# A change to a kernel

A Trainium2 kernel in raw Bass. Each change is traced through the code before it is run; then its result is given, and at the end why.

## The inputs

From the reference program:

~~~python
kernel_name = 'mk_adj_resnorm_d1_adj_r2_350559'
_drawn_inputs = setup_inputs
def setup_inputs(seed: int=0):
    np.random.seed(seed)
    _w = jnp.asarray
    def _rec_inputs():
        import jax
        import jax.numpy as jnp
        _gk = jax.random.key(seed)
        x = -0.006082 + 1.001 * jax.random.normal(jax.random.fold_in(_gk, 1), (32, 256, 64), jnp.float32)
        _a = jax.random.bernoulli(jax.random.fold_in(_gk, 2), 0.0078125, (32, 256, 256))
        _a = jnp.logical_or(_a, jnp.swapaxes(_a, -1, -2))
        _a = jnp.logical_or(_a, jnp.eye(256, dtype=bool))
        _af = _a.astype(jnp.float32)
        _af = _af * jax.random.uniform(jax.random.fold_in(_gk, 3), (32, 256, 256), jnp.float32, 0.05, 4.42607)
        adj = _af
        return (x, adj)
    x, adj = _rec_inputs()
    def _L0_gnn_setup():
        import jax, jax.numpy as jnp
        import numpy as np
        key = jax.random.key(seed)
        ks = jax.random.split(key, 6)
        B, N, F, H, O = (2, 256, 64, 192, 64)
        x = jax.random.normal(ks[0], (B, N, F), dtype=jnp.float32)
        adj = jax.random.normal(ks[1], (B, N, N), dtype=jnp.float32)
        W1 = jax.random.normal(ks[2], (2 * F, H), dtype=jnp.float32) * (1.0 / np.sqrt(2 * F))
        b1 = jax.random.normal(ks[3], (H,), dtype=jnp.float32) * 0.02
        W2 = jax.random.normal(ks[4], (H, O), dtype=jnp.float32) * (1.0 / np.sqrt(H))
        b2 = jax.random.normal(ks[5], (O,), dtype=jnp.float32) * 0.02
        return {'x': x, 'adj': adj, 'W1': W1, 'b1': b1, 'W2': W2, 'b2': b2}
    _L0_gnn_all = _L0_gnn_setup()
    _L0_gnn_in = {k: v for k, v in _L0_gnn_all.items() if k in ('W1', 'b1', 'W2', 'b2')}
    del _L0_gnn_all
    return {'x': x, 'adj': adj, 'L0_gnn_W1': _L0_gnn_in['W1'], 'L0_gnn_b1': _L0_gnn_in['b1'], 'L0_gnn_W2': _L0_gnn_in['W2'], 'L0_gnn_b2': _L0_gnn_in['b2']}
def setup_inputs(seed=0):
    import zlib
    import numpy as np
    out = dict(_drawn_inputs(seed))
    spreads = {}
    factors = {'L0_gnn_b1': 3.735}
    for name, (base, spread) in spreads.items():
        noise = np.random.default_rng([zlib.crc32(name.encode()), seed]).standard_normal(out[name].shape)
        drawn = base * np.exp(spread * noise) if base else spread * noise
        out[name] = jnp.asarray(drawn.astype(out[name].dtype))
    for name, factor in factors.items():
        out[name] = (out[name] * factor).astype(out[name].dtype)
    return out
~~~

## The kernel

This version passes the check below. Parts that the changes do not touch are left out, as marked.

~~~python
from contextlib import ExitStack
import numpy as np
import concourse.bass as bass
from concourse import mybir
ALU = mybir.AluOpType
ACT = mybir.ActivationFunctionType
F32 = mybir.dt.float32
BF16 = mybir.dt.bfloat16
F16 = mybir.dt.float16
I32 = mybir.dt.int32
AX = mybir.AxisListType
GRAPHS, N, F, H, O = 32, 256, 64, 192, 64
EPS = 1e-5
P = 128
NT = N // P
# ... lines 16 to 21 stand in the diff
START = [sum(CAPS[:s]) for s in range(len(CAPS))]
COLS = sum(CAPS)
BIG_SLOTS = len(CAPS) - NSMALL
def slots_given(rank):
    return sum(c > rank for c in CAPS)
UNITS = [
# ... lines 28 to 39 left out
NU = len(UNITS)
BANKS = 3
# ... lines 42 to 50 left out
NHOT = BIG_SLOTS + 1
GENERAL_STEPS = 7
CONSTS = {}
def constants():
    p = np.arange(P)[:, None]
    node = np.arange(TILES * P)[None, :] % N
# ... lines 57 to 64 stand in the diff
            np.repeat(MARK + BIG_SLOTS + np.arange(NSMALL), SMALL)[None, :], (P, NSMALL * SMALL)),
        marks=np.broadcast_to(MARK + np.arange(N)[None, :], (P, N)),
# ... lines 67 to 72 left out
    return np.ascontiguousarray(np.concatenate(list(parts.values()), axis=1).astype(np.float32))
class Pair:
    def __init__(self, i, offset, general=False):
        base = PAIRS if general else 0
        self.n = 2 * i + (offset + base)
        self.half = i + (offset + base) // 2
        self.side = offset % 2
        self.data = 2 * i + offset
        self.general = general
        self.i, self.offset = i, offset
    def follows(self, k):
        return not isinstance(self.n, int) or self.n >= k
    def next(self):
        return Pair(self.i, self.offset + 1, self.general)
    def prev(self):
        return Pair(self.i, self.offset - 1, self.general)
def build(nc, x, xT, adj, w1, b1, w2, b2, consts, out):
# ... lines 90 to 93 left out
    with ExitStack() as ctx:
        def sb(name, shape, dt=F32):
            return ctx.enter_context(nc.sbuf_tensor(name, shape, dt))
        def bank(name):
            return ctx.enter_context(nc.psum_tensor(name, [P, 512], F32))
        def sem(name):
            return ctx.enter_context(nc.semaphore(name))
        def both(name, shape, dt=F32):
            return [sb(f"{name}{s}", shape, dt) for s in range(2)]
        cst = sb("cst", [P, consts.shape[1]])
        def const(name):
# ... lines 105 to 111 stand in the diff
        ones = sb("ones", [P, P], BF16)
        small_marks = sb("small_marks", [P, NSMALL * SMALL], F16)
        w1a = sb("w1a", [F, H])
        w1b = sb("w1b", [F, H])
        w1ab = sb("w1ab", [F, H])
        w1n = sb("w1n", [F, H])
        b1m = sb("b1m", [P, 1])
# ... lines 119 to 154 stand in the diff
        st = both("st", [P, N])
        NTMP = 3
# ... lines 157 to 168 left out
        bx0, bx1, bx2, bx3 = (bank(f"bx{i}") for i in range(4))
        by = bank("by")
# ... lines 171 to 182 stand in the diff
        maskT_ready = sem("maskT_ready")
        maskT_copied = sem("maskT_copied")
# ... lines 185 to 200 stand in the diff
        shifted = sem("shifted")
        clamped, reduced = sem("clamped"), sem("reduced")
        added = sem("added")
        permT_ready, permT_copied = sem("permT_ready"), sem("permT_copied")
        y_ready, y_copied = sem("y_ready"), sem("y_copied")
        z_ready, z_added = sem("z_ready"), sem("z_added")
# ... lines 207 to 213 left out
        def general_loop(eng, body, after=None):
# ... lines 215 to 225 left out
        def _(eng):
            eng.dma_start(cst[:, :], consts[:, :]).then_inc(consts_loaded, 16)
            def load_adj(pair):
                if not pair.general and pair.follows(2):
                    eng.wait_ge(masks_ready, pair.n - 1)
                eng.dma_start(adj_sb[pair.side][:, :, :], adj_v[pair.data]).then_inc(adj_loaded[pair.side], 16)
            def load_xT(pair):
                if not pair.general and pair.follows(2):
                    eng.wait_ge(v_ready, 2 * (pair.n - 1))
# ... lines 235 to 251 stand in the diff
            load_x(Pair(0, 0))
            eng.dma_start(w1a[:, :], w1[0:F, :]).then_inc(weights_loaded, 16)
            eng.dma_start(w1b[:, :], w1[F:2 * F, :]).then_inc(weights_loaded, 16)
            for half in range(2):
                rows = slice(half * HT, half * HT + HT)
                eng.dma_start(b1t[rows, :], b1[P:H].rearrange("(h one) -> h one", one=1)).then_inc(weights_loaded, 16)
# ... lines 258 to 274 stand in the diff
            def general(pair):
# ... lines 276 to 284 left out
        def _(eng):
            def split_x(pair):
# ... lines 287 to 289 left out
                eng.tensor_tensor(xr[:, :, :], x_sb[pair.side][:, :, :], xh[:, :, :],
                                  ALU.subtract).then_inc(xr_ready, 1)
# ... lines 292 to 322 stand in the diff
            with eng.Fori(1, PAIRS // 2) as i:
                prepare(Pair(i, 0))
                prepare(Pair(i, 1))
            eng.wait_ge(over_added, PAIRS + 1)
            eng.tensor_copy(over_int[:, :], over_sum[:, :]).then_inc(over_all, 1)
            general_loop(eng, prepare)
# ... lines 329 to 339 stand in the diff
                    eng.wait_ge(xs_ready, pair.n)
                eng.copy(xh[:, :, :], x_sb[pair.side][:, :, :]).then_inc(xh_ready, 1)
            def middle_x(pair):
                eng.wait_ge(xr_ready, pair.n + 1)
                eng.copy(xm[:, :, :], xr[:, :, :]).then_inc(xm_ready, 1)
# ... lines 345 to 351 left out
            def copy_slots(pair):
                if not pair.general and pair.follows(1):
                    eng.wait_ge(hot_ready, NHOT * pair.n)
                for g, b in enumerate((bx0, bx1)):
# ... lines 356 to 371 stand in the diff
                    eng.wait_ge(u_ready, 2 * pair.n)
                eng.copy(xs[:, :], bx2[0:F, :]).then_inc(xs_copied, 1)
            def copy_u(pair):
                if not pair.general and pair.follows(2):
# ... lines 376 to 385 stand in the diff
                    eng.wait_ge(gathered, NU * (pair.n - 1))
# ... lines 387 to 396 stand in the diff
                    eng.wait_ge(z_ready, pair.n)
                eng.copy(permT[:, :, :].rearrange("p t n -> p (t n)"), bx3[:, :].bitcast(BF16)).then_inc(permT_copied, 1)
            def copy_y(pair):
                eng.wait_ge(y_ready, pair.n + 1)
                if pair.follows(1):
                    eng.wait_ge(z_ready, pair.n)
                eng.copy(y_sb[:, :, :].rearrange("p t o -> p (t o)"), by[:, 0:TILES * O]).then_inc(y_copied, 1)
            def deviation(pair):
                eng.wait_ge(moments_ready, 5 * (pair.n + 1))
                if pair.follows(1):
                    eng.wait_ge(rstd_ready, pair.n)
# ... lines 408 to 434 stand in the diff
            with eng.Fori(1, PAIRS // 2 - 1) as i:
                body(Pair(i, 0))
# ... lines 437 to 440 left out
            def general(pair):
                body(pair.prev(), finish=False)
                body(pair.next(), prepare=False)
            general_loop(eng, general)
# ... lines 445 to 453 stand in the diff
                    eng.matmul(bx0[:, c * P:c * P + P], deg16[pair.side][:, c:c + 1].to_broadcast([P, P]),
                               ident[:, :], start=True, stop=False)
                    last = eng.matmul(bx0[:, c * P:c * P + P], ones[0:1, :], tie_row[0:1, c * P:c * P + P],
                                      start=False, stop=True)
# ... lines 458 to 465 stand in the diff
                            last = eng.matmul(b[:, k * N:k * N + N], mask[pair.side][:, g * NT + t, k * P:k * P + P],
                                              perm[pair.side][:, g * NT + t, :], start=(t == 0), stop=(t == NT - 1))
                    last.then_inc(maskT_ready, 1)
# ... lines 469 to 492 left out
            def sort_x(pair):
                eng.wait_ge(xl_ready, pair.n + 1)
                eng.wait_ge(maskT_copied, 2 * pair.n + 2)
                steps = [(t, part) for t in range(NT) for part in (xh, xm, xl)]
                for g in range(2):
                    for s, (t, part) in enumerate(steps):
                        last = eng.matmul(bx2[0:F, g * N:g * N + N], part[:, g * NT + t, :],
                                          perm[pair.side][:, g * NT + t, :], start=(s == 0),
                                          stop=(s == len(steps) - 1))
                last.then_inc(xs_ready, 1)
            def hidden_u(pair):
                eng.wait_ge(xs_copied, pair.n + 1)
                eng.wait_ge(slots_copied, 2 * pair.n + 2)
                eng.matmul(bx0[:, :], w1ab[:, 0:P], xs[:, :], start=True, stop=True).then_inc(u_ready, 1)
                for g in range(2):
                    last = eng.matmul(bx1[g * HT:g * HT + HT, 0:N], w1ab[:, P:H], xs[:, g * N:g * N + N],
                                      start=True, stop=True, skip_group_check=True)
# ... lines 510 to 517 stand in the diff
                                      w1n[0:F, :], start=True, stop=True)
                last.then_inc(v_ready, 1)
# ... lines 520 to 526 stand in the diff
                        for t in range(NT):
                            at = (g * NT + r) * N + t * P
                            last = eng.transpose(to[:, at:at + P], perm[pair.side][:, g * NT + t, r * P:r * P + P],
                                                 ident[:, :])
                last.then_inc(permT_ready, 1)
            def project(pair):
                if pair.general:
# ... lines 534 to 550 stand in the diff
                eng.wait_ge(permT_copied, pair.n + 1)
                for g in range(2):
                    for t in range(NT):
                        at = TILES * O + (g * NT + t) * O
                        for r in range(NT):
                            last = eng.matmul(by[:, at:at + O], permT[:, g * NT + r, t * P:t * P + P],
# ... lines 557 to 563 stand in the diff
                            last = eng.matmul(b[:, g * n:g * n + n], part[side][:, g * NT + k, 0:P],
                                              selection(g * NT + k), start=(s == 0), stop=(s == len(steps) - 1))
                else:
                    for s, (k, part) in enumerate(steps):
                        for g in range(2):
                            last = eng.matmul(b[g * HT:g * HT + HT, 0:n], part[side][:, g * NT + k, P:H],
# ... lines 570 to 572 left out
            def gather(pair, unit):
                tile, s0, s1, _ = UNITS[unit]
                c0, n = unit_cols(unit)
                if unit == 0:
                    eng.wait_ge(vl_ready, 2 * (pair.n + 1))
                eng.wait_ge(hot_ready, NHOT * pair.n + min(s1, NHOT))
                if unit >= BANKS:
                    eng.wait_ge(shifted, NSHIFT * pair.n + SHIFTS_BEFORE[unit - BANKS + 1])
                else:
                    before_it = max(u for u in range(NU) if u % BANKS == unit)
                    if pair.follows(1):
                        eng.wait_ge(shifted, NSHIFT * (pair.n - 1) + SHIFTS_BEFORE[before_it + 1])
# ... lines 585 to 627 stand in the diff
            body(Pair(0, 1))
# ... lines 629 to 650 left out
        def _(eng):
            eng.memset(over_sum[:, :], 0.0).then_inc(over_added, 1)
            for half in range(2):
# ... lines 654 to 688 stand in the diff
                if pair.follows(2):
                    eng.wait_ge(y_ready, pair.n - 1)
                side = pair.side
                if pair.general:
                    eng.memset(sm[side][:, :, :], 0.0).then_inc(sums_started, 2)
                    eng.memset(st[side][:, :], 0.0).then_inc(sums_started, 1)
                    return
                eng.scalar_tensor_tensor(out=sm[side][:, :, :].rearrange("p g r -> p (g r)"),
                                         in0=um[side][:, :, :].rearrange("p g r -> p (g r)"), scalar=0.0,
                                         in1=bx3[:, :], op0=ALU.max, op1=ALU.mult).then_inc(sums_started, 1)
                for g in range(2):
                    rows = slice(g * HT, g * HT + HT)
                    eng.scalar_tensor_tensor(out=st[side][rows, :], in0=ut[side][rows, :], scalar=0.0,
                                             in1=bx3[rows, g * N:g * N + N], op0=ALU.max,
# ... lines 703 to 714 stand in the diff
                    if pair.follows(2):
                        eng.wait_ge(gathered, NU * (pair.n - 1))
# ... lines 717 to 739 left out
            def shift(pair, unit):
                tile = UNITS[unit][0]
                side = pair.side
                eng.wait_ge(gathered, NU * pair.n + unit + 1)
                b, to = ring[unit % BANKS], tmp[unit % NTMP]
                for first, slots in UNITS[unit][3]:
                    cap = CAPS[first]
                    if tile == "main":
                        u = um[side][:, :, 0:cap].unsqueeze(2).broadcast_to([P, 2, slots, cap])
                    else:
                        u = ut[side][:, 0:cap].unsqueeze(1).broadcast_to([P, slots, cap])
                    eng.tensor_tensor(views(pair, unit, (first, slots), to), views(pair, unit, (first, slots), b),
                                      u, ALU.add).then_inc(shifted, 1)
            def add(pair, unit):
# ... lines 754 to 761 left out
                for first, slots in UNITS[unit][3]:
# ... lines 763 to 780 left out
                    else:
                        part, to = small_sum[:, 0, :], sums[:, 0:SMALL]
# ... lines 783 to 787 left out
                    eng.tensor_tensor(to, to, part, ALU.add).then_inc(added, 1)
                    done += 1
# ... lines 790 to 798 stand in the diff
                eng.wait_ge(stats_ready, TILES * (pair.n + 1))
                eng.tensor_tensor(apart[:, :], stats[:, :, 1], stats[:, :, 4], ALU.subtract).then_inc(moments_ready, 1)
                eng.tensor_tensor(within[:, :], stats[:, :, 2], stats[:, :, 5], ALU.add).then_inc(moments_ready, 1)
# ... lines 802 to 808 left out
            def scale(pair):
# ... lines 810 to 815 left out
                for c in range(TILES):
                    last = eng.tensor_scalar(o_sb[side][:, c, :], z[:, c, :], mean[:, c:c + 1], rstd[:, c:c + 1],
                                             ALU.subtract, ALU.mult)
# ... lines 819 to 828 stand in the diff
                new = pair.next()
                old = pair.prev()
                shift(pair, 0)
                if prepare:
# ... lines 833 to 874 stand in the diff
            body(Pair(0, 1))
# ... lines 876 to 938 left out
~~~

## The check

Each version is built for the chip and then run in the instruction-level simulator with its race detector on. The run must end, and the outputs must be finite and agree with the reference within bounds. A version can fail by a data race, a semaphore race, a deadlock, NaN or inf, wrong values, a read of memory that it has not written, or a refusal by the build. The simulator fills memory that was never written with NaN and refuses most reads of bytes that still belong to an earlier tile.

## Change 1, to the kernel above

~~~diff
--- before.py
+++ after.py
@@ -16,6 +16,11 @@
 PAIRS = GRAPHS // 2
 HT = H - P
 TILES = 2 * NT
+X_CHUNKS = 4
+TOP = 13
+LEAST_BOUND = 2.0 ** -80
+EXPONENT = 0x7F800000
+BIAS, MANTISSA = 127, 23
 MARK = 2 * N
 SMALL, NSMALL = 16, 8
 CAPS = [256, 256, 256, 224, 184, 128, 88, 48, 48] + [SMALL] * NSMALL
@@ -57,8 +62,9 @@
     parts = dict(
         ident=np.eye(P),
         iota=np.broadcast_to(np.arange(N)[None, :], (P, N)),
+        signs=np.broadcast_to(2 * np.arange(N)[None, :] - (N - 1), (P, N)),
         tie_row=np.broadcast_to((N - 1 - node) / N, (P, 2 * N)),
-        tie_col=(N - 1 - (np.arange(TILES)[None, :] % NT * P + p)) / N,
+        neg_tie_col=-(N - 1 - (np.arange(TILES)[None, :] % NT * P + p)) / N,
         neg_given=np.broadcast_to([-slots_given(r) for r in range(N)] * 2, (P, 2 * N)),
         before=(p < np.arange(P)[None, :]) + MARK * np.eye(P),
         small_marks=np.broadcast_to(
@@ -105,7 +111,7 @@
             at, n = CONSTS[name]
             return cst[:, at:at + n]
         ident = sb("ident", [P, P], BF16)
-        iota = sb("iota", [P, N], BF16)
+        signs = sb("signs", [P, N], BF16)
         tie_row = sb("tie_row", [P, 2 * N], BF16)
         neg_given = sb("neg_given", [P, 2 * N], BF16)
         before = sb("before", [P, P], BF16)
@@ -119,36 +125,50 @@
         b1t = sb("b1t", [P, 1])
         w2m = sb("w2m", [P, O])
         w2t = sb("w2t", [P, 2, O])
-        b2r = sb("b2r", [1, O])
+        b2b = sb("b2b", [P, O])
+        ones32 = sb("ones32", [P, P])
+        x_all = sb("x_all", [P, X_CHUNKS, GRAPHS * N * F // P // X_CHUNKS])
+        x_max = sb("x_max", [P, X_CHUNKS])
+        x_max1 = sb("x_max1", [P, 1])
+        x_top = sb("x_top", [1, 1])
+        w_abs = sb("w_abs", [F, H])
+        w_top = sb("w_top", [P, 1])
+        bound = sb("bound", [P, 1])
+        bound1 = sb("bound1", [P, 1])
+        power = sb("power", [P, 1], I32)
+        up_bits = sb("up_bits", [P, 1], I32)
+        down = sb("down", [P, 1])
+        w1s = sb("w1s", [F, H])
+        b1ms, b1ts = sb("b1ms", [P, 1]), sb("b1ts", [P, 1])
+        w2ms, w2ts = sb("w2ms", [P, O]), sb("w2ts", [P, 2, O])
         adj_sb = both("adj_sb", [P, TILES, N])
         x_sb = both("x_sb", [P, TILES, F])
         xT_sb = both("xT_sb", [F, 2 * N])
         mask = both("mask", [P, TILES, N], BF16)
         deg = both("deg", [P, TILES])
         deg16 = both("deg16", [P, TILES], BF16)
-        key = sb("key", [P, TILES])
+        neg_key = sb("neg_key", [P, TILES])
         rank = sb("rank", [P, TILES])
         junk = sb("junk", [P, TILES, N], BF16)
+        junk2 = sb("junk2", [P, TILES, N], BF16)
         perm = both("perm", [P, TILES, N], BF16)
         permT = sb("permT", [P, TILES, N])
         maskT = sb("maskT", [P, TILES, N], BF16)
         slotT = sb("slotT", [P, TILES, N], F16)
         hot = both("hot", [P, TILES, COLS], BF16)
-        excess = sb("excess", [1, 2 * N])
         excess_junk = sb("excess_junk", [1, 2 * N])
         over = sb("over", [1, 1])
         over_sum = sb("over_sum", [1, 1])
         over_int = sb("over_int", [1, 1], I32)
-        deg_row = both("deg_row", [1, 2 * N])
+        xb = both("xb", [P, TILES, F])
+        db = sb("db", [P, TILES, F])
         xh = sb("xh", [P, TILES, F], BF16)
         xm = sb("xm", [P, TILES, F], BF16)
         xl = sb("xl", [P, TILES, F], BF16)
         xr = sb("xr", [P, TILES, F])
         xs = sb("xs", [F, 2 * N])
-        vr = sb("vr", [P, TILES, H])
-        vh = both("vh", [P, TILES, H], BF16)
-        vm = both("vm", [P, TILES, H], BF16)
-        vl = both("vl", [P, TILES, H], BF16)
+        vh = both("vh", [P, TILES, H], F16)
+        vl = both("vl", [P, TILES, H], F16)
         um = both("um", [P, 2, N])
         ut = both("ut", [P, N])
         sm = both("sm", [P, 2, N])
@@ -171,12 +191,16 @@
         ring = [bank(f"ring{i}") for i in range(BANKS)]
         consts_loaded, weights_loaded = sem("consts_loaded"), sem("weights_loaded")
         consts_ready, weights_ready = sem("consts_ready"), sem("weights_ready")
+        x_all_loaded = [sem(f"x_all_loaded{c}") for c in range(X_CHUNKS)]
+        scale_step = sem("scale_step")
+        w_sums_ready, x_turned, x_top_spread = sem("w_sums_ready"), sem("x_turned"), sem("x_top_spread")
         adj_loaded = [sem(f"adj_loaded{s}") for s in range(2)]
         x_loaded = [sem(f"x_loaded{s}") for s in range(2)]
         xT_loaded = [sem(f"xT_loaded{s}") for s in range(2)]
         stored = [sem(f"stored{s}") for s in range(2)]
         masks_ready = sem("masks_ready")
         degrees_ready = sem("degrees_ready")
+        degrees_copied = sem("degrees_copied")
         keys_ready = sem("keys_ready")
         ranks_ready = sem("ranks_ready")
         perm_ready = sem("perm_ready")
@@ -185,16 +209,15 @@
         slots_ready = sem("slots_ready")
         slots_copied = sem("slots_copied")
         excess_ready = sem("excess_ready")
-        excess_copied = sem("excess_copied")
         over_ready = sem("over_ready")
         over_added = sem("over_added")
-        deg_row_ready = sem("deg_row_ready")
+        db_ready, xb_ready = sem("db_ready"), sem("xb_ready")
         xh_ready, xr_ready = sem("xh_ready"), sem("xr_ready")
         xm_ready, xl_ready = sem("xm_ready"), sem("xl_ready")
         xs_ready, xs_copied = sem("xs_ready"), sem("xs_copied")
         u_ready, u_copied = sem("u_ready"), sem("u_copied")
         v_ready, vh_ready = sem("v_ready"), sem("vh_ready")
-        vr_ready, vm_ready, vl_ready = sem("vr_ready"), sem("vm_ready"), sem("vl_ready")
+        vl_ready = sem("vl_ready")
         sums_started = sem("sums_started")
         hot_ready = sem("hot_ready")
         gathered = sem("gathered")
@@ -235,17 +258,16 @@
                 eng.dma_start(xT_sb[pair.side][:, :], xT_v[pair.data]).then_inc(xT_loaded[pair.side], 16)
             def load_x(pair):
                 if not pair.general and pair.follows(2):
-                    eng.wait_ge(z_added, pair.n - 1)
+                    eng.wait_ge(xb_ready, pair.n - 1)
                 eng.dma_start(x_sb[pair.side][:, :, :], x_v[pair.data]).then_inc(x_loaded[pair.side], 16)
             def store(pair):
                 eng.wait_ge(normed, pair.n + 1)
                 eng.dma_start(out_v[pair.data], o_sb[pair.side][:, :, :]).then_inc(stored[pair.side], 16)
-            def body(pair, first=False, ahead=2):
-                if ahead == 2:
+            def body(pair, first=False, ahead=True):
+                if ahead:
                     load_adj(pair.next().next())
                     load_xT(pair.next().next())
-                if ahead >= 1:
-                    load_x(pair.next())
+                    load_x(pair.next().next())
                 if not first:
                     store(pair.prev())
             load_adj(Pair(0, 0))
@@ -258,17 +280,22 @@
                 eng.dma_start(w2t[rows, half, :], w2[P:H, :]).then_inc(weights_loaded, 16)
             eng.dma_start(b1m[:, :], b1[0:P].rearrange("(h one) -> h one", one=1)).then_inc(weights_loaded, 16)
             eng.dma_start(w2m[:, :], w2[0:P, :]).then_inc(weights_loaded, 16)
-            eng.dma_start(b2r[:, :], b2.rearrange("(one o) -> one o", one=1)).then_inc(weights_loaded, 16)
+            eng.dma_start(b2b[:, :], b2.rearrange("(one o) -> one o", one=1).broadcast_to([P, O])
+                          ).then_inc(weights_loaded, 16)
+            x_all_v = x.rearrange("g n f -> (g n f)").rearrange("(p c m) -> p c m", p=P, c=X_CHUNKS)
+            for c in range(X_CHUNKS):
+                eng.dma_start(x_all[:, c, :], x_all_v[:, c, :]).then_inc(x_all_loaded[c], 16)
             load_xT(Pair(0, 0))
             load_adj(Pair(0, 1))
             load_xT(Pair(0, 1))
+            load_x(Pair(0, 1))
             body(Pair(0, 0), first=True)
             body(Pair(0, 1))
             with eng.Fori(1, (PAIRS - 2) // 2) as i:
                 body(Pair(i, 0))
                 body(Pair(i, 1))
-            body(Pair(0, PAIRS - 2), ahead=1)
-            body(Pair(0, PAIRS - 1), ahead=0)
+            body(Pair(0, PAIRS - 2), ahead=False)
+            body(Pair(0, PAIRS - 1), ahead=False)
             store(Pair(0, PAIRS - 1))
             for side in range(2):
                 eng.wait_ge(stored[side], 16 * (PAIRS // 2))
@@ -292,31 +319,25 @@
                 eng.wait_ge(xm_ready, pair.n + 1)
                 eng.wait_ge(xr_ready, pair.n + 1)
                 eng.tensor_tensor(xl[:, :, :], xr[:, :, :], xm[:, :, :], ALU.subtract).then_inc(xl_ready, 1)
-            def row_of_degrees(pair):
-                eng.wait_ge(excess_copied, pair.n + 1)
+            def residual(pair):
+                eng.wait_ge(degrees_ready, TILES * (pair.n + 1))
+                eng.tensor_tensor(db[:, :, :], deg[pair.side][:, :].unsqueeze(2).broadcast_to([P, TILES, F]),
+                                  b2b[:, :].unsqueeze(1).broadcast_to([P, TILES, F]), ALU.mult).then_inc(db_ready, 1)
+                eng.wait_ge(db_ready, pair.n + 1)
                 if pair.follows(2):
-                    eng.wait_ge(y_ready, pair.n - 1)
-                if pair.general:
-                    eng.tensor_tensor(deg_row[pair.side][:, :], excess[:, :],
-                                      ones[0:1, 0:1].to_broadcast([1, 2 * N]), ALU.mult).then_inc(deg_row_ready, 1)
-                    return
-                eng.tensor_tensor(deg_row[pair.side][:, :], excess[:, :], neg_given[0:1, :],
-                                  ALU.subtract).then_inc(deg_row_ready, 1)
+                    eng.wait_ge(z_added, pair.n - 1)
+                eng.tensor_tensor(xb[pair.side][:, :, :], db[:, :, :], x_sb[pair.side][:, :, :],
+                                  ALU.add).then_inc(xb_ready, 1)
+            def count_over(pair):
                 eng.wait_ge(over_ready, pair.n + 1)
                 eng.wait_ge(over_added, pair.n + 1)
                 eng.tensor_tensor(over_sum[:, :], over_sum[:, :], over[:, :], ALU.add).then_inc(over_added, 1)
-            def split_v(pair, g):
-                eng.wait_ge(vm_ready, 2 * pair.n + g + 1)
-                if not pair.general and pair.follows(2):
-                    eng.wait_ge(gathered, NU * (pair.n - 1))
-                c = slice(g * NT, g * NT + NT)
-                eng.tensor_tensor(vl[pair.side][:, c, :], vr[:, c, :], vm[pair.side][:, c, :],
-                                  ALU.subtract).then_inc(vl_ready, 1)
             def prepare(pair):
                 split_x(pair)
-                row_of_degrees(pair)
-                split_v(pair, 0)
-                split_v(pair, 1)
+                residual(pair)
+                if not pair.general:
+                    count_over(pair)
+            eng.wait_ge(weights_loaded, 16 * 9)
             eng.wait_ge(consts_ready, 7)
             prepare(Pair(0, 0))
             prepare(Pair(0, 1))
@@ -329,11 +350,25 @@
         @block.scalar
         def _(eng):
             eng.wait_ge(consts_loaded, 16)
-            for to, name in ((ident, "ident"), (iota, "iota"), (tie_row, "tie_row"), (neg_given, "neg_given"),
+            for to, name in ((ident, "ident"), (signs, "signs"), (tie_row, "tie_row"), (neg_given, "neg_given"),
                              (before, "before"), (small_marks, "small_marks")):
                 eng.copy(to[:, :], const(name)).then_inc(consts_ready, 1)
-            eng.wait_ge(weights_loaded, 16 * 9)
-            eng.mul(w1n[:, :], w1b[:, :], -1.0).then_inc(weights_ready, 1)
+            def degrees(pair):
+                eng.wait_ge(masks_ready, pair.n + 1)
+                if pair.follows(2):
+                    eng.wait_ge(xb_ready, pair.n - 1)
+                for c in range(TILES):
+                    eng.activation(junk[:, c, :], mask[pair.side][:, c, :], ACT.Copy,
+                                   accum_out=deg[pair.side][:, c:c + 1]).then_inc(degrees_ready, 1)
+            def ranks(pair):
+                eng.wait_ge(keys_ready, pair.n + 1)
+                if pair.follows(1):
+                    eng.wait_ge(perm_ready, pair.n)
+                for c in range(TILES):
+                    g = c // NT
+                    last = eng.activation(junk2[:, c, :], bx0[:, g * N:g * N + N], ACT.Sign,
+                                          bias=neg_key[:, c:c + 1], accum_out=rank[:, c:c + 1])
+                last.then_inc(ranks_ready, 1)
             def high_x(pair):
                 eng.wait_ge(x_loaded[pair.side], 16 * (pair.half + 1))
                 if pair.follows(1):
@@ -356,16 +391,10 @@
                     eng.wait_ge(slots_ready, 2 * pair.n + g + 1)
                     eng.copy(slotT[:, g * NT:g * NT + NT, :].rearrange("p t r -> p (t r)"),
                              b[:, :]).then_inc(slots_copied, 1)
-            def copy_excess(pair):
+            def look_over(pair):
                 eng.wait_ge(excess_ready, pair.n + 1)
-                if pair.follows(1):
-                    eng.wait_ge(deg_row_ready, pair.n)
-                eng.copy(excess[:, :], bx3[0:1, :]).then_inc(excess_copied, 1)
-                if not pair.general:
-                    eng.wait_ge(excess_copied, pair.n + 1)
-                    eng.wait_ge(over_added, pair.n + 1)
-                    eng.activation(excess_junk[:, :], excess[:, :], ACT.Relu,
-                                   accum_out=over[:, :]).then_inc(over_ready, 1)
+                eng.wait_ge(over_added, pair.n + 1)
+                eng.activation(excess_junk[:, :], bx3[0:1, :], ACT.Relu, accum_out=over[:, :]).then_inc(over_ready, 1)
             def copy_xs(pair):
                 eng.wait_ge(xs_ready, pair.n + 1)
                 if pair.follows(1):
@@ -376,10 +405,10 @@
                     eng.wait_ge(shifted, NSHIFT * (pair.n - 1))
                 eng.wait_ge(u_ready, 2 * pair.n + 1)
                 eng.activation(um[pair.side][:, :, :].rearrange("p g r -> p (g r)"), bx0[:, :], ACT.Identity,
-                               bias=b1m[:, 0:1]).then_inc(u_copied, 1)
+                               bias=b1ms[:, 0:1]).then_inc(u_copied, 1)
                 eng.wait_ge(u_ready, 2 * pair.n + 2)
                 eng.activation(ut[pair.side][:, :], bx1[:, 0:N], ACT.Identity,
-                               bias=b1t[:, 0:1]).then_inc(u_copied, 1)
+                               bias=b1ts[:, 0:1]).then_inc(u_copied, 1)
             def high_v(pair, g):
                 eng.wait_ge(v_ready, 2 * pair.n + g + 1)
                 if not pair.general and pair.follows(2):
@@ -387,10 +416,6 @@
                 b = (bx2, bx1)[g]
                 eng.copy(vh[pair.side][:, g * NT:g * NT + NT, :].rearrange("p t h -> p (t h)"),
                          b[:, 0:NT * H]).then_inc(vh_ready, 1)
-            def middle_v(pair, g):
-                eng.wait_ge(vr_ready, 2 * pair.n + g + 1)
-                eng.copy(vm[pair.side][:, g * NT:g * NT + NT, :],
-                         vr[:, g * NT:g * NT + NT, :]).then_inc(vm_ready, 1)
             def copy_permT(pair):
                 eng.wait_ge(permT_ready, pair.n + 1)
                 if pair.follows(1):
@@ -408,27 +433,28 @@
                 eng.activation(std[:, :], spread[:, :], ACT.Sqrt, scale=1.0 / O,
                                bias=const("eps")).then_inc(std_ready, 1)
             def body(pair, prepare=True, finish=True):
-                if prepare:
-                    new = pair.next()
+                new, old = pair.next(), pair.prev()
                 if finish:
-                    old = pair.prev()
                     copy_permT(old)
+                if prepare:
+                    high_v(new, 0)
+                    high_v(new, 1)
+                    high_x(new)
+                    degrees(new)
+                    middle_x(new)
+                if finish:
                     copy_y(old)
                 if prepare:
-                    high_x(new)
-                    middle_x(new)
+                    ranks(new)
                     copy_maskT(new)
                 if finish:
                     deviation(old)
                 if prepare:
-                    copy_excess(new)
                     copy_slots(new)
+                    if not pair.general:
+                        look_over(new)
                     copy_xs(new)
                     copy_u(new)
-                    high_v(new, 0)
-                    high_v(new, 1)
-                    middle_v(new, 0)
-                    middle_v(new, 1)
             body(Pair(0, -1), finish=False)
             body(Pair(0, 0), finish=False)
             body(Pair(0, 1))
@@ -445,9 +471,14 @@
         @block.tensor
         def _(eng):
             eng.wait_ge(consts_ready, 7)
-            eng.wait_ge(weights_ready, 4)
+            eng.wait_ge(scale_step, X_CHUNKS + 1)
+            eng.matmul(ring[0][:, 0:H], ones32[0:F, :], w_abs[:, :], start=True, stop=True).then_inc(w_sums_ready, 1)
+            eng.wait_ge(scale_step, X_CHUNKS + 2)
+            eng.matmul(ring[1][0:1, 0:P], x_max1[:, :], const("ident"), start=True, stop=True).then_inc(x_turned, 1)
+            eng.wait_ge(scale_step, X_CHUNKS + 4)
+            eng.matmul(ring[2][:, 0:1], ones32[0:1, :], x_top[:, :], start=True, stop=True).then_inc(x_top_spread, 1)
             def keys(pair):
-                eng.wait_ge(degrees_ready, 2 * (pair.n + 1))
+                eng.wait_ge(degrees_copied, 2 * (pair.n + 1))
                 if pair.follows(1):
                     eng.wait_ge(u_copied, 2 * pair.n)
                 for c in range(TILES):
@@ -458,8 +489,7 @@
                 last.then_inc(keys_ready, 1)
             def turn_masks(pair):
                 eng.wait_ge(perm_ready, pair.n + 1)
-                if pair.follows(1):
-                    eng.wait_ge(vr_ready, 2 * pair.n)
+                eng.wait_ge(vl_ready, 2 * (pair.n + 1))
                 for g, b in enumerate((bx1, bx2)):
                     for k in range(NT):
                         for t in range(NT):
@@ -510,8 +540,10 @@
                 last.then_inc(u_ready, 1)
             def hidden_v(pair, g):
                 eng.wait_ge(xT_loaded[pair.side], 16 * (pair.half + 1))
-                if g == 1:
-                    eng.wait_ge(u_copied, 2 * pair.n + 2)
+                if not pair.follows(1):
+                    eng.wait_ge(weights_ready, 9)
+                if pair.follows(1):
+                    eng.wait_ge(u_copied, 2 * pair.n)
                 b = (bx2, bx1)[g]
                 for t in range(NT):
                     last = eng.matmul(b[:, t * H:t * H + H], xT_sb[pair.side][:, (g * NT + t) * P:(g * NT + t + 1) * P],
@@ -520,7 +552,8 @@
             def turn_perm(pair, next_started=True):
                 eng.wait_ge(perm_ready, pair.n + 1)
                 eng.wait_ge(sums_started, 3 * (pair.n + (2 if next_started else 1)))
-                eng.wait_ge(excess_copied, pair.n + (2 if next_started else 1))
+                if not pair.general:
+                    eng.wait_ge(over_ready, pair.n + (2 if next_started else 1))
                 to = bx3[:, :].bitcast(BF16)
                 for g in range(2):
                     for r in range(NT):
@@ -534,17 +567,14 @@
                     eng.wait_ge(general_step, (pair.data + 1) * (N * GENERAL_STEPS))
                 else:
                     eng.wait_ge(added, NADD * (pair.n + 1))
-                eng.wait_ge(deg_row_ready, pair.n + 1)
                 if pair.follows(1):
                     eng.wait_ge(z_added, pair.n)
                 for g in range(2):
                     for r in range(NT):
                         to = by[:, (g * NT + r) * O:(g * NT + r + 1) * O]
                         cols = slice(r * P, r * P + P)
-                        eng.matmul(to, sm[pair.side][:, g, cols], w2m[:, :], start=True, stop=False)
-                        eng.matmul(to, st[pair.side][:, cols], w2t[:, g, :], start=False, stop=False)
-                        last = eng.matmul(to, deg_row[pair.side][0:1, g * N + r * P:g * N + r * P + P], b2r[:, :],
-                                          start=False, stop=True)
+                        eng.matmul(to, sm[pair.side][:, g, cols], w2ms[:, :], start=True, stop=False)
+                        last = eng.matmul(to, st[pair.side][:, cols], w2ts[:, g, :], start=False, stop=True)
                 last.then_inc(y_ready, 1)
             def unsort_y(pair):
                 eng.wait_ge(y_copied, pair.n + 1)
@@ -557,7 +587,7 @@
                                               y_sb[:, g * NT + r, :], start=(r == 0), stop=(r == NT - 1))
                 last.then_inc(z_ready, 1)
             def gather_into(side, b, tile, selection, n):
-                steps = [(k, part) for k in range(NT) for part in (vh, vm, vl)]
+                steps = [(k, part) for k in range(NT) for part in (vh, vl)]
                 if tile == "main":
                     for g in range(2):
                         for s, (k, part) in enumerate(steps):
@@ -585,43 +615,45 @@
                 b = ring[unit % BANKS]
                 gather_into(pair.side, b, tile, lambda c: hot[pair.side][:, c, c0:c0 + n], n).then_inc(gathered, 1)
             def prepare_all(pair):
+                hidden_v(pair, 0)
+                hidden_v(pair, 1)
                 keys(pair)
                 turn_masks(pair)
                 excesses(pair)
+                sort_x(pair)
                 number_slots(pair)
-                sort_x(pair)
                 hidden_u(pair)
-                hidden_v(pair, 0)
-                hidden_v(pair, 1)
             def body(pair, prepare=True, finish=True):
                 new = pair.next()
                 old = pair.prev()
                 gather(pair, 0)
+                if finish:
+                    turn_perm(old)
+                if prepare:
+                    hidden_v(new, 0)
+                    hidden_v(new, 1)
                 gather(pair, 1)
                 if finish:
-                    turn_perm(old)
                     project(old)
+                gather(pair, 2)
                 if prepare:
                     keys(new)
-                gather(pair, 2)
                 gather(pair, 3)
                 if finish:
                     unsort_y(old)
+                gather(pair, 4)
                 if prepare:
                     turn_masks(new)
                     excesses(new)
-                gather(pair, 4)
-                if prepare:
+                gather(pair, 5)
+                if prepare:
+                    sort_x(new)
                     number_slots(new)
-                    sort_x(new)
-                gather(pair, 5)
+                gather(pair, 6)
+                gather(pair, 7)
                 if prepare:
                     hidden_u(new)
-                    hidden_v(new, 0)
-                gather(pair, 6)
-                if prepare:
-                    hidden_v(new, 1)
-                for unit in range(7, NU):
+                for unit in range(8, NU):
                     gather(pair, unit)
             prepare_all(Pair(0, 0))
             body(Pair(0, 0), finish=False)
@@ -654,35 +686,68 @@
                 other = slice((1 - half) * HT, (2 - half) * HT)
                 eng.memset(w2t[other, half, :], 0.0).then_inc(weights_ready, 1)
             eng.memset(ones[:, :], 1.0).then_inc(consts_ready, 1)
-            eng.wait_ge(weights_loaded, 16 * 9)
-            eng.tensor_tensor(w1ab[:, :], w1a[:, :], w1b[:, :], ALU.add).then_inc(weights_ready, 1)
+            eng.memset(ones32[:, :], 1.0).then_inc(weights_ready, 1)
             eng.wait_ge(consts_ready, 7)
             def masks(pair):
                 eng.wait_ge(adj_loaded[pair.side], 16 * (pair.half + 1))
                 if pair.follows(2):
                     eng.wait_ge(excess_ready, pair.n - 1)
-                for c in range(TILES):
-                    last = eng.tensor_scalar(mask[pair.side][:, c, :], adj_sb[pair.side][:, c, :], 0.0, None,
-                                             ALU.is_gt, ALU.add, accum_out=deg[pair.side][:, c:c + 1])
-                last.then_inc(masks_ready, 1)
-                eng.wait_ge(masks_ready, pair.n + 1)
-                eng.tensor_copy(deg16[pair.side][:, :], deg[pair.side][:, :]).then_inc(degrees_ready, 1)
-                eng.tensor_tensor(key[:, :], deg[pair.side][:, :], const("tie_col"),
-                                  ALU.add).then_inc(degrees_ready, 1)
-            def ranks(pair):
-                eng.wait_ge(keys_ready, pair.n + 1)
-                for c in range(TILES):
-                    g = c // NT
-                    last = eng.tensor_scalar(junk[:, c, :], bx0[:, g * N:g * N + N], key[:, c:c + 1], None,
-                                             ALU.is_gt, ALU.add, accum_out=rank[:, c:c + 1])
-                last.then_inc(ranks_ready, 1)
+                eng.tensor_scalar(mask[pair.side][:, :, :], adj_sb[pair.side][:, :, :], 0.0, None,
+                                  ALU.is_gt).then_inc(masks_ready, 1)
+            def degree_keys(pair):
+                eng.wait_ge(degrees_ready, TILES * (pair.n + 1))
+                eng.tensor_copy(deg16[pair.side][:, :], deg[pair.side][:, :]).then_inc(degrees_copied, 1)
+                if pair.follows(1):
+                    eng.wait_ge(ranks_ready, pair.n)
+                eng.scalar_tensor_tensor(out=neg_key[:, :], in0=deg[pair.side][:, :], scalar=-1.0,
+                                         in1=const("neg_tie_col"), op0=ALU.mult,
+                                         op1=ALU.add).then_inc(degrees_copied, 1)
+            def permutation(pair):
                 eng.wait_ge(ranks_ready, pair.n + 1)
                 if pair.follows(2):
                     eng.wait_ge(permT_ready, pair.n - 1)
                 for c in range(TILES):
-                    last = eng.tensor_scalar(perm[pair.side][:, c, :], iota[:, :], rank[:, c:c + 1], None,
+                    last = eng.tensor_scalar(perm[pair.side][:, c, :], signs[:, :], rank[:, c:c + 1], None,
                                              ALU.is_equal)
                 last.then_inc(perm_ready, 1)
+            def scale_weights():
+                eng.wait_ge(weights_loaded, 16 * 9)
+                eng.scalar_tensor_tensor(out=w_abs[:, :], in0=w1b[:, :], scalar=-1.0, in1=w1b[:, :],
+                                         op0=ALU.mult, op1=ALU.max).then_inc(scale_step, 1)
+                for c in range(X_CHUNKS):
+                    eng.wait_ge(x_all_loaded[c], 16)
+                    eng.tensor_reduce(x_max[:, c:c + 1], x_all[:, c, :], AX.X, ALU.max,
+                                      apply_absolute_value=True).then_inc(scale_step, 1)
+                eng.wait_ge(scale_step, X_CHUNKS + 1)
+                eng.tensor_reduce(x_max1[:, :], x_max[:, :], AX.X, ALU.max).then_inc(scale_step, 1)
+                eng.wait_ge(w_sums_ready, 1)
+                eng.tensor_reduce(w_top[:, :], ring[0][:, 0:H], AX.X, ALU.max).then_inc(scale_step, 1)
+                eng.wait_ge(x_turned, 1)
+                eng.tensor_reduce(x_top[:, :], ring[1][0:1, 0:P], AX.X, ALU.max).then_inc(scale_step, 1)
+                eng.wait_ge(x_top_spread, 1)
+                eng.wait_ge(scale_step, X_CHUNKS + 4)
+                eng.tensor_tensor(bound[:, :], ring[2][:, 0:1], w_top[:, :], ALU.mult).then_inc(scale_step, 1)
+                eng.wait_ge(scale_step, X_CHUNKS + 5)
+                eng.tensor_scalar(bound1[:, :], bound[:, :], LEAST_BOUND, None, ALU.max).then_inc(scale_step, 1)
+                eng.wait_ge(scale_step, X_CHUNKS + 6)
+                eng.tensor_scalar(power[:, :], bound1[:, :].bitcast(I32), EXPONENT, None,
+                                  ALU.bitwise_and).then_inc(scale_step, 1)
+                eng.wait_ge(scale_step, X_CHUNKS + 7)
+                eng.tensor_scalar(up_bits[:, :], power[:, :], -1.0, float((2 * BIAS + TOP - 1) << MANTISSA),
+                                  ALU.mult, ALU.add).then_inc(scale_step, 1)
+                eng.tensor_scalar(down[:, :], power[:, :].bitcast(F32), 2.0 ** (1 - TOP), None,
+                                  ALU.mult).then_inc(scale_step, 1)
+                eng.tensor_tensor(w1s[:, :], w1a[:, :], w1b[:, :], ALU.add).then_inc(scale_step, 1)
+                eng.wait_ge(scale_step, X_CHUNKS + 10)
+                up = up_bits[:, :].bitcast(F32)
+                eng.tensor_scalar(w1n[:, :], w1b[:, :], up[0:F, :], -1.0, ALU.mult, ALU.mult
+                                  ).then_inc(weights_ready, 1)
+                eng.tensor_scalar(w1ab[:, :], w1s[:, :], up[0:F, :], None, ALU.mult).then_inc(weights_ready, 1)
+                eng.tensor_scalar(b1ms[:, :], b1m[:, :], up, None, ALU.mult).then_inc(weights_ready, 1)
+                eng.tensor_scalar(b1ts[:, :], b1t[:, :], up, None, ALU.mult).then_inc(weights_ready, 1)
+                eng.wait_ge(weights_ready, 2)
+                eng.tensor_scalar(w2ms[:, :], w2m[:, :], down[:, 0:1], None, ALU.mult).then_inc(weights_ready, 1)
+                eng.tensor_scalar(w2ts[:, :, :], w2t[:, :, :], down[:, 0:1], None, ALU.mult).then_inc(weights_ready, 1)
             def start_sums(pair):
                 eng.wait_ge(u_copied, 2 * (pair.n + 1))
                 eng.wait_ge(excess_ready, pair.n + 1)
@@ -703,12 +768,12 @@
                                              op1=ALU.mult).then_inc(sums_started, 1)
             def rest_v(pair, g):
                 eng.wait_ge(vh_ready, 2 * pair.n + g + 1)
-                if pair.follows(1):
-                    eng.wait_ge(vl_ready, 2 * pair.n)
+                if not pair.general and pair.follows(2):
+                    eng.wait_ge(gathered, NU * (pair.n - 1))
                 c = slice(g * NT, g * NT + NT)
-                eng.tensor_tensor(vr[:, c, :].rearrange("p t h -> p (t h)"), (bx2, bx1)[g][:, 0:NT * H],
+                eng.tensor_tensor(vl[pair.side][:, c, :].rearrange("p t h -> p (t h)"), (bx2, bx1)[g][:, 0:NT * H],
                                   vh[pair.side][:, c, :].rearrange("p t h -> p (t h)"),
-                                  ALU.subtract).then_inc(vr_ready, 1)
+                                  ALU.subtract).then_inc(vl_ready, 1)
             def selections(pair, first, last):
                 if first == 0:
                     eng.wait_ge(slots_copied, 2 * (pair.n + 1))
@@ -790,9 +855,10 @@
             def normalise(pair):
                 side = pair.side
                 eng.wait_ge(z_ready, pair.n + 1)
+                eng.wait_ge(xb_ready, pair.n + 1)
                 zf = z[:, :, :].rearrange("p t o -> p (t o)")
                 eng.tensor_tensor(zf, by[:, TILES * O:2 * TILES * O],
-                                  x_sb[side][:, :, :].rearrange("p t f -> p (t f)"), ALU.add).then_inc(z_added, 1)
+                                  xb[side][:, :, :].rearrange("p t f -> p (t f)"), ALU.add).then_inc(z_added, 1)
                 eng.wait_ge(z_added, pair.n + 1)
                 for c in range(TILES):
                     eng.bn_stats(stats[:, c, :], z[:, c, :]).then_inc(stats_ready, 1)
@@ -819,10 +885,13 @@
                 last.then_inc(normed, 1)
             def prepare_all(pair):
                 masks(pair)
-                ranks(pair)
-                start_sums(pair)
+                if not pair.follows(1):
+                    scale_weights()
                 rest_v(pair, 0)
                 rest_v(pair, 1)
+                degree_keys(pair)
+                permutation(pair)
+                start_sums(pair)
                 if not pair.general:
                     selections(pair, 0, NHOT)
             def body(pair, prepare=True, finish=True):
@@ -833,42 +902,44 @@
                     masks(new)
                 shift(pair, 1)
                 add(pair, 0)
+                if prepare:
+                    rest_v(new, 0)
+                    rest_v(new, 1)
                 shift(pair, 2)
-                if prepare:
-                    ranks(new)
                 add(pair, 1)
+                if prepare:
+                    degree_keys(new)
                 shift(pair, 3)
                 add(pair, 2)
                 shift(pair, 4)
+                if prepare:
+                    permutation(new)
                 add(pair, 3)
                 if finish:
                     normalise(old)
                 shift(pair, 5)
                 add(pair, 4)
+                shift(pair, 6)
+                add(pair, 5)
                 if finish:
                     scale(old)
-                shift(pair, 6)
-                add(pair, 5)
-                if prepare:
-                    start_sums(new)
-                    rest_v(new, 0)
                 shift(pair, 7)
                 add(pair, 6)
                 if prepare:
-                    rest_v(new, 1)
-                    selections(new, 0, 1)
+                    selections(new, 0, 2)
                 shift(pair, 8)
                 add(pair, 7)
                 if prepare:
-                    selections(new, 1, 3)
+                    start_sums(new)
+                    selections(new, 2, 4)
                 shift(pair, 9)
                 add(pair, 8)
                 if prepare:
-                    selections(new, 3, 5)
+                    selections(new, 4, 7)
                 shift(pair, 10)
                 add(pair, 9)
                 if prepare:
-                    selections(new, 5, NHOT)
+                    selections(new, 7, NHOT)
                 add(pair, 10)
             prepare_all(Pair(0, 0))
             body(Pair(0, 0), finish=False)
~~~

### Trace

1. Hunks in order.
 - Constants: `X_CHUNKS`, `TOP`, exponent numbers; `signs` and `neg_tie_col` replace the iota tile and `tie_col`.
 - Buffers: weight-scaling tiles, `x_all` [128,4,1024], `junk2`, `xb`, `db` appear; `vh`/`vl` become F16; `vm`, `vr`, `deg_row`, `excess`, `key` go.
 - Semaphores: `scale_step`, `x_all_loaded`, `degrees_copied`, `db_ready`, `xb_ready` and three matmul ones.
 - Sync queue: `b2b` and four `x_all` loads; `load_x` runs two pairs ahead.
 - GpSimd: `residual`, `count_over`. Scalar: `degrees`, `ranks` by Sign, `look_over` from `bx3`.
 - Tensor: three prelude matmuls in the ring banks; `hidden_v` moves before `keys`; two-part gather.
 - Vector: `scale_weights`, split key and permutation, new interleaving.

2. `scale_step` by count: `w_abs` 1, four chunks to 5, `x_max1` 6, `w_top` 7, `x_top` 8, `bound` 9, `bound1` 10, `power` 11, `up_bits` 12, `down` 13, `w1s` 14. Tensor waits are 5, 6 and 8; Vector waits 5, 8, 9, 10, 11 and 14. Each stands after the producer it needs. `w_top` waits `w_sums_ready`, which needs only 5, so no cycle forms.

3. `weights_ready`: two `w2t` memsets, `ones32` (3), `w1n` 4, `w1ab` 5, `b1ms` 6, `b1ts` 7, `w2ms` 8, `w2ts` 9. All come from Vector. `hidden_v` of pair 0 waits 9, so `hidden_u` and `project` behind it on Tensor are covered, and `copy_u`'s biases follow through `u_ready`. `weights_loaded` is w1a, w1b, four half loads, b1m, w2m, b2b: nine, matching `16 * 9`.

4. Could the prelude read `ones32` unwritten? Its memset precedes on Vector the op that raises `scale_step` to 5, and Tensor waits for 5. `const("ident")` is reached through `consts_ready` 7, which Scalar raises only after `consts_loaded`.

5. Ring banks: Vector reads ring[0..2] before `rest_v`; gather unit 0 waits `vl_ready` ≥ 2, so the first gather writes follow those reads.

6. Numbers of the scaling. Take bound about 30: exponent field 131. `up_bits` = (266−131)<<23, a float of 2^8; `down` = 2^4·2^-12 = 2^-8, the inverse. The multiplicand has few significant bits, so fp32 arithmetic is exact. |v·up| < 2^13 stays inside F16. High plus low F16 parts carry about 22 bits. The bit-and immediate is a raw 32-bit pattern according to the Trainium skill's page on DVE scalar operands. The bound is max|x| times the largest column sum of |w1b|, computed by `ones32` against `w_abs`, so it covers `w1n`'s product.

7. Ranks: Sign summed gives greater − less = 2r − 255, and `signs` holds 2n − 255. Odd numbers up to 255 fit bf16. Keys differ by at least 1/256, held exactly in PSUM and in `neg_key`; the self difference is exactly 0. The permutation stays exact.

8. Residual algebra: `deg*b2` was added in sorted order before unsorting; now it joins x in original order and is added to z. The two are equal. `sm`/`st` with `w2ms`/`w2ts` undo the scale, since ReLU commutes with a positive power of two and both `u` and `v` are scaled.

9. Reuse of `deg`: `degrees(n)` waits `xb_ready` n−1, so GpSimd has finished pair n−2. Vector's reads of pair n−2 precede `keys`, and Scalar waited `keys_ready` in `ranks(n-2)`. `rank` is protected by `perm_ready`, `neg_key` by `ranks_ready`. `xb[side]` is overwritten after `z_added` n−1. `db` is single: its next write follows its last read on the same GpSimd stream, and between them `split_x` waits `xr_ready` for a subtraction issued after that read.

10. `x_sb`: pair n loads after `xb_ready` n−1. Besides residual, its readers are `high_x`, which feeds the split, and the subtraction that precedes residual on GpSimd. Pairs 0 and 1 load in the prologue; `Fori(1,7)` ends loading 14 and 15, so the unloading bodies need nothing.

11. Banks bx1/bx2. `hidden_v(new)` waits `u_copied` 2n: the previous `ut` has left bx1, and `u` needed `xs_copied`, so bx2 is drained. `turn_masks` waits `vl_ready` 2(n+1), which follows both the Scalar and Vector reads. `rest_v` waits `vh_ready`, so those two engines do not read one bank together.

12. Bank bx3: can `look_over` on Scalar and `start_sums` on Vector read it at once? The Trainium skill's PSUM page counts read against read as a collision. `look_over(new)` precedes `copy_u(new)` on Scalar, and `start_sums` waits `u_copied` 2(n+1). Its increment follows the earlier Scalar instruction on a strict FIFO queue. `turn_perm` then waits `sums_started` and `over_ready`. `unsort_y(old)` waits `permT_copied` before `excesses(new)`. These hold.

13. Deadlock, body p = 5 (old 4, new 6). Tensor: gather 0, turn_perm(4), hidden_v(6), gather 1, project(4), gather 2, keys(6). Vector: shift 0, masks(6), shift 1, rest_v(6); its needs sit before gather 2. `degree_keys(6)` follows shift 2 and add 1; gather 2 precedes `keys(6)`. Scalar does high_v, high_x, degrees, middle_x, copy_y(4), ranks(6). Permutation(6) follows shift 4, and gather 4 precedes `turn_masks(6)`. Normalise(4) needs `unsort_y(4)`, before gather 4. Start_sums(6) follows shift 8, and `hidden_u(6)` precedes gather 8.

14. GpSimd in that trip: residual(6) waits `z_added` 5, which is normalise(4), same body. `split_x(6)` comes earlier, so `middle_x(6)` does not depend on it. `look_over(6)` needs the count of pair 5, whose residual needed only pair 3. No loop appears. At the start, pair 0 needs only `masks(0)`, the prelude and loads.

15. Selections: ranges 0–2, 2–4, 4–7, 7–10 cover NHOT = 10 once. Gather steps shrink to four per unit with start and stop taken from `len(steps)`.

16. Legality. `x_all` adds 16 KiB; `hot` is 2×12,928 bytes and the other printed tiles leave the sum far below 208 KiB. New PSUM operands are read by Scalar and Vector only, one per Vector instruction. The gather now mixes F16 stationary with BF16 moving; the Trainium skill does not say whether that pair is refused. The general pair code is partly left out, so reuse of removed names there cannot be judged.

17. Weighing: no printed line gives a fault. The riskiest access is `look_over` on `bx3` beside `start_sums`, closed by `eng.wait_ge(u_copied, 2 * (pair.n + 1))`. What remains is a possible builder refusal over mixed operands. The forecast is that the version will pass.

Verdict before the run: it passes the check (chance of passing: 79 in 100).

### Result

The version passed the check.

## Why change 1 passed

A near version failed with a data race:

~~~text
RaceCondition: Single-core race (core 0)
READ(xb1) without proper synchronization with prior op WRITE(xb1) which is Pool instruction #84, but this READ is only synchronized with Pool instructions through #82.
Prior Instruction I-301 :  PL TensorTensor wait:S[z_added]>=R[Pool_tmp_265] out=[dt.float32@xb1_set:[[256, 128], [1, 256]]] in=[dt.float32@db_set:[[256, 128], [1, 256]], dt.float32@x_sb1_set:[[256, 128], [1, 256]]] op=AluOpType.add  update:S[xb_ready]++1
[cut]
~~~

From that version to this one:

~~~diff
--- before.py
+++ after.py
@@ -856,4 +856,5 @@
                 side = pair.side
                 eng.wait_ge(z_ready, pair.n + 1)
+                eng.wait_ge(xb_ready, pair.n + 1)
                 zf = z[:, :, :].rearrange("p t o -> p (t o)")
                 eng.tensor_tensor(zf, by[:, TILES * O:2 * TILES * O],
~~~

The weakest place is a cross-engine read: GpSimd writes `xb[pair.side]` in `residual`, and Vector reads it in `normalise`. `eng.wait_ge(xb_ready, pair.n + 1)` orders the two directly. For the last pair, `z_ready` concerns the Tensor output in `by` and says nothing of `xb`.

Without that line, the near version reports a READ of `xb1` against the Pool add at #84, synchronized only through #82. In `prepare` the Pool order is the `xl` subtraction, the `db` multiply, the `xb` add, so #82 is likely the `xl` write. `sort_x` waits `xl_ready`, which reaches Vector through `u_copied` in `start_sums`.

Most pairs had indirect cover. `degrees(new)` waits `xb_ready` at `pair.n - 1`, so `degree_keys(new)` already places Vector behind the old pair's add; the next pair's `xl` does so too. The last pair has no successor, so it is likely the one caught: of pairs 0 to 15, 15 is odd and uses `xb1`. The message does not name the pair.

The rule, that a cross-engine read needs a wait reaching the write itself and not an earlier instruction of that engine, comes from the message; the Trainium skill's overview says that engines synchronize only through semaphores.

The trace in hindsight. The outcome was right, but step 17 picked `look_over` on `bx3` as the riskiest access. The trace never tested Vector's read of `xb` against its Pool write: step 9 covers only the overwrite ("`xb[side]` is overwritten after `z_added` n−1"), and step 14 only the deadlock side. Recounting gives the same `scale_step` total of 14, nine `weights_ready`, `up` 2^8 and `down` 2^-8, ten selections, and 12,928 bytes for each `hot`. The pass settles step 16's doubt about mixed F16 and BF16 operands for the builder and simulator; on a chip it is not run. Steps 12 and 16 touch code partly left out.

To carry over. When a change moves an operand's producer to another engine, look for a wait that reaches that exact write, and test the last iteration, where cover borrowed from the next iteration's waits is gone.
